# A change to a kernel

A Trainium2 kernel in raw Bass. Each change is traced through the code before it is run; then its result is given, and at the end why.

## The inputs

From the reference program:

~~~python
kernel_name = 'mk_adj_ffn_d1_adj_r2_c386f8'
~~~

The reference program's inputs, by name, type and shape:

~~~text
x: float32 [64, 128, 128]
adj: int32 [64, 128, 128]
L0_gnn_weight: float32 [3, 128, 128]
L0_gnn_w_ih: float32 [384, 128]
L0_gnn_w_hh: float32 [384, 128]
L0_gnn_b_ih: float32 [384]
L0_gnn_b_hh: float32 [384]
L0_ffn_W1: float32 [128, 512]
L0_ffn_b1: float32 [512]
L0_ffn_Wg: float32 [512, 8]
L0_ffn_bg: float32 [8]
L0_ffn_Wd: float32 [8, 512, 128]
L0_ffn_bd: float32 [8, 128]
~~~

## The kernel

This version passes the check below. Parts that the changes do not touch are left out, as marked.

~~~python
import concourse.bass as bass
from concourse import mybir
from contextlib import ExitStack
fp32 = mybir.dt.float32
f32r = mybir.dt.float32r
bf16 = mybir.dt.bfloat16
i32 = mybir.dt.int32
u32 = mybir.dt.uint32
ALU = mybir.AluOpType
ACT = mybir.ActivationFunctionType
AX = mybir.AxisListType
P = 128
GR = 4
NT = GR * P
LAYERS = 3
QUAD = 4
UNITS = QUAD * LAYERS
def build(nc, x, adj, W, w_ih, w_hh, b_ih, b_hh, W1, b1, Wg, bg, Wd, bd, out):
    GRAPHS = x.shape[0]
    GROUPS = GRAPHS // GR
    QUADS = GROUPS // QUAD
    TOK = GRAPHS * P
    HID = W1.shape[1]
    KC = HID // P
    CT = P // KC
    E = Wd.shape[0]
    EPS = 1e-5
    REGION = TOK + P
    ROW = P + 4
    MEAN, RSTD, PROB, TOKEN = P, P + 1, P + 2, P + 3
    SLOTS = (TOK + E * (P - 1)) // P
    SGROUPS = -(-SLOTS // GR)
    FINE = SGROUPS - 3
    RING = 6
    NOBODY = 1 << 20
    EARLY = 8
    ACT_ROWS = 3
    EARLY_SG = (EARLY * GR - E + 1) // GR
    EARLY_SLOTS = EARLY_SG * GR
    LATE_SLOTS = SLOTS - EARLY_SLOTS
    h_out = out.rearrange("a n c -> (a n) c")
    sorted_rows = nc.dram_tensor("sorted_rows", ((E + 1) * REGION, ROW), fp32).ap()
    ctx = ExitStack()
    with ctx:
        def sb(name, shape, dt=fp32):
            return ctx.enter_context(nc.sbuf_tensor(name, shape, dt))
        def sem(name):
            return ctx.enter_context(nc.semaphore(name))
        ident = sb("ident", [P, P])
        half = sb("half", [P, QUAD * GR])
        before = sb("before", [P, P], bf16)
# ... lines 52 to 62 left out
        bd_bc = sb("bd_bc", [P, E * P])
# ... lines 64 to 69 left out
        A = sb("A", [P, QUAD, NT], f32r)
        hT = sb("hT", [P, QUAD, NT])
        hT_hi, hT_lo = sb("hT_hi", [P, QUAD, NT], f32r), sb("hT_lo", [P, QUAD, NT], f32r)
        hn_hi, hn_lo = sb("hn_hi", [P, 2, NT], f32r), sb("hn_lo", [P, 2, NT], f32r)
# ... lines 74 to 77 left out
        xn = sb("xn", [P, QUAD, NT])
# ... lines 79 to 83 left out
        lg4 = sb("lg4", [P, 2, GR, E])
# ... lines 85 to 107 left out
        tables = sb("tables", [1, 3, P], i32)
# ... lines 109 to 112 left out
        HT = adj_f[:, 0:2 * KC * NT].rearrange("p (b k n) -> p b k n", b=2, k=KC)
        rows = adj_f[:, 2 * KC * NT:2 * KC * NT + RING * GR * ROW].rearrange(
            "p (b s r) -> p b s r", b=RING, s=GR)
        home = sb("home", [P, SGROUPS, GR], u32)
        yb = r_sb[:, :, :].rearrange("p b (s c) -> p b s c", s=GR)
        yo = cand[:, :, :].rearrange("p b (s c) -> p b s c", s=GR)
        bank = [ctx.enter_context(nc.psum_tensor(f"bank{i}", [P, NT], fp32)) for i in range(8)]
        pR, pZ, pGH, pGI, pAG, pT, pF, pX = bank
        WF = (pGI, pF, pX)
        LG = (pX, pAG)
# ... lines 123 to 135 left out
        aghi_ok, r_ok, z_ok, n_ok, hnhi_ok, hthi_ok, h0_ok, h0hi_ok, x0hi_ok = (
            sem(n) for n in ("aghi_ok", "r_ok", "z_ok", "n_ok", "hnhi_ok", "hthi_ok", "h0_ok", "h0hi_ok", "x0hi_ok"))
# ... lines 138 to 141 left out
        diff_ok, zd_ok, htlo_ok, x0lo_ok, x0lo_first = (
            sem(n) for n in ("diff_ok", "zd_ok", "htlo_ok", "x0lo_ok", "x0lo_first"))
        g_bn, g_mv, g_rstd, g_xn, g_t, g_xhi, g_xlo, g_w1, g_h, g_lg, g_lgT = (
            sem("g_" + n) for n in ("bn", "mv", "rstd", "xn", "t", "xhi", "xlo", "w1", "h", "lg", "lgT"))
        g_dve, g_sh, g_oh, g_th, g_rk, g_prob, g_pos, g_out, g_pdve, g_place, g_base = (
            sem("g_" + n) for n in ("dve", "sh", "oh", "th", "rk", "prob", "pos", "out", "pdve", "place", "base"))
        g_xn_act, g_shift = sem("g_xn_act"), sem("g_shift")
        g_tok, g_nw, g_lg4 = sem("g_tok"), sem("g_nw"), sem("g_lg4")
# ... lines 150 to 152 left out
        e_in, e_xn, e_t, e_xhi, e_xlo, e_w1, e_h, e_y, e_yb, e_yo, e_out = (
            sem("e_" + n) for n in ("in", "xn", "t", "xhi", "xlo", "w1", "h", "y", "yb", "yo", "out"))
        e_home = sem("e_home")
        e_out = [e_out, sem("e_out_odd")]
        e_in = [e_in] + [sem(f"e_in{n}") for n in range(1, RING)]
        def hold(eng, s, value):
            if not isinstance(value, int) or value > 0:
                eng.wait_ge(s, value)
        def places(engine, row, sg, top):
            _, found = nc.values_load_multi_w_load_instructions(row[0:1, sg * GR:sg * GR + slots(sg)], engines=(engine,),
                                                                min_val=0, max_val=top)
            return found
        def settle(eng):
            eng.sem_inc(passed, 1)
        UN = UNITS * QUADS
        KINDS = {"all": (0, 1, 2), "first": (0,), "later": (1, 2), "inner": (0, 1), "last": (2,)}
        def layer(u):
            return (u % UNITS) // QUAD
        def exists(u):
            return 0 <= u < UN
        def first(u):
            return exists(u) and layer(u) == 0
        def made(kind, u):
            return sum(1 for v in range(u + 1) if layer(v) in KINDS[kind])
        def group(u):
            return (u // UNITS) * QUAD + u % QUAD
        def graph0(u):
            return group(u) * GR
        def ahead(s):
            return (3, 3, 2, 1, 3) if s < 3 else (9, 8, 5, 2, 2)
        STATS, SCALE, NORMAL, SPLIT, EDGES = range(5)
        EARLY_STATS = GROUPS - QUAD
        GATE_STATS = 3 + UNITS
        def before_gate(g):
            return GATE_STATS + (g // QUAD) * UNITS + (g % QUAD) * 2
        FIRST_STEPS = 3
        RETIRE = (9, 12, 15)
        ACT_UNITS = 2
        FFN_WEIGHTS = UN - 9
        GATE_ROWS = UN - 7
        def landed(n, ways):
            return (n // ways + 1) * (GR * 16)
        def inside(s, n):
            return 0 <= s < n
        FFN_LOADS = 16 * 6
        def slots(sg):
            return min(GR, SLOTS - sg * GR)
        def cols(sg):
            return slots(sg) * P
        def sent(half):
            return sum(slots(sg) for sg in range(SGROUPS) if sg % 2 == half)
        block = ctx.enter_context(nc.Block())
        @block.sync
        def _(sp):
            xv = x.rearrange("g n c -> n g c")
            av = adj.rearrange("g s t -> s g t")
            def load_x(g):
                sp.dma_start(xres[:, g * GR:(g + 1) * GR, :], xv[:, g * GR:(g + 1) * GR, :]).then_inc(x_in[g % 2], 16)
            def load_adj(g):
                sp.dma_start(adj_i[:, g * GR:(g + 1) * GR, :], av[:, g * GR:(g + 1) * GR, :]).then_inc(adj_in[g % 2], 16)
            load_x(0)
            sp.dma_start(wraw[:, 3:6, :], w_hh.rearrange("(g p) e -> p g e", p=P)).then_inc(hh_in, 16)
            load_adj(0)
            for g in range(1, GROUPS):
                if g >= 2:
                    sp.wait_ge(x_in[g % 2], g // 2 * 16)
                    sp.wait_ge(adj_in[g % 2], g // 2 * 16)
                load_x(g)
                load_adj(g)
            sp.dma_start(w1raw[:], W1[:, :]).then_inc(ffn_in, 16)
            sp.dma_start(wd_sb[:].rearrange("p (e k c) -> p e k c", e=E, k=KC),
                         Wd.rearrange("e (k p) c -> p e k c", p=P)).then_inc(ffn_in, 16)
            sp.wait_ge(padded, 1)
            sp.dma_start(wg_sb[:, :, 0:E], Wg.rearrange("(k p) e -> p k e", p=P)).then_inc(ffn_in, 16)
            sp.dma_start(b1c[:], b1.rearrange("(k p) -> p k", p=P), allow_slow_non_contiguous=True).then_inc(ffn_in, 16)
            sp.dma_start(bd_bc[:], bd.rearrange("e c -> (e c)").partition_broadcast(P)).then_inc(ffn_in, 16)
            sp.dma_start(bg_bc[:], bg.partition_broadcast(P)).then_inc(ffn_in, 16)
            sp.wait_ge(c_gp, 8)
            sp.dma_start(sorted_rows[E * REGION:E * REGION + P, :], padrow[:]).then_inc(pad_ok, 16)
            def load_rows(sg):
                start = places(mybir.EngineType.SP, row_tab, sg, E * REGION)
                if sg >= RING:
                    sp.wait_ge(e_yo, (sg - RING + 1) * GR)
                for j in range(slots(sg)):
                    sp.dma_start(rows[:, sg % RING, j, :], sorted_rows[bass.ds(start[j], P), :]).then_inc(
                        e_in[sg % RING], 16)
            sp.wait_ge(tab_ok, 1)
            sp.wait_ge(g_early, EARLY * GR * 16)
            for sg in range(RING):
                load_rows(sg)
            sp.wait_ge(t_ends, 1)
            for e in range(E):
                end = sp.value_load(pad_tab[0:1, e:e + 1], min_val=e * REGION, max_val=e * REGION + TOK)
                sp.dma_start(sorted_rows[bass.ds(end, P), :], padrow[:]).then_inc(pad_ok, 16)
            for sg in range(RING, EARLY_SG):
                load_rows(sg)
            sp.wait_ge(tab_ok, 2)
            sp.wait_ge(g_late, (GROUPS - EARLY) * GR * 16)
            sp.wait_ge(pad_ok, (E + 1) * 16)
            for sg in range(EARLY_SG, SGROUPS):
                load_rows(sg)
            sp.wait_ge(e_out[0], sent(0) * 16)
            sp.wait_ge(e_out[1], sent(1) * 16)
        @block.gpsimd
        def _(pool):
# ... lines 258 to 260 left out
            nc.gpsimd.memset(oh[:, :, GR, :], 0.0).then_inc(c_msk, 1)
            pool.wait_ge(c_id, 1)
            nc.gpsimd.affine_select(out=ident[:], in_=ident[:], compare_op=ALU.not_equal, fill=1.0, base=0,
                                    pattern=[[-1, P]], channel_multiplier=1).then_inc(c_id, 1)
            pool.wait_ge(c_msk, 2)
            nc.gpsimd.affine_select(out=before[:], in_=ones[:], compare_op=ALU.is_gt, fill=0.0, base=0,
                                    pattern=[[1, P]], channel_multiplier=-1).then_inc(c_msk, 1)
# ... lines 268 to 274 left out
            nc.gpsimd.memset(padrow[:, TOKEN:ROW], float(NOBODY)).then_inc(c_gp, 1)
            pool.wait_ge(c_gp, 8)
            nc.gpsimd.memset(used[:, E:E + 1], 0.0).then_inc(t_zero, 1)
            def first_rows_low(u):
                hold(pool, x0hi_ok, made("first", u))
                nc.gpsimd.tensor_tensor(hn_lo[:, u % 2, :], xn[:, u % QUAD, :],
                                        hn_hi[:, u % 2, :].bitcast(fp32), ALU.subtract).then_inc(x0lo_ok, 1)
            def old_state(u):
                g, b = u % QUAD, u % 2
                hold(pool, n_ok, made("all", u))
                nc.gpsimd.tensor_tensor(diff[:, b, :], hT[:, g, :], n_sb[:, b, :], ALU.subtract).then_inc(diff_ok, 1)
                hold(pool, diff_ok, made("all", u))
                nc.gpsimd.tensor_tensor(diff[:, b, :], z_sb[:, g, :], diff[:, b, :], ALU.mult).then_inc(zd_ok, 1)
            def first_step(s):
                if s == 0:
                    first_rows_low(1)
                    row_scale(2)
                if s == 1:
                    row_scale(3)
                    first_rows_low(2)
                    old_state(0)
                if s == 2:
                    first_rows_low(3)
                    old_state(1)
                    state_low(0)
            def state_low(u):
                hold(pool, hthi_ok, made("inner", u))
                nc.gpsimd.tensor_tensor(hT_lo[:, u % QUAD, :], hT[:, u % QUAD, :], hT_hi[:, u % QUAD, :].bitcast(fp32),
                                        ALU.subtract).then_inc(htlo_ok, 1)
            def step_gnn(s):
                if first(s + 1):
# ... lines 306 to 316 left out
            def row_scale(u):
                var = mv[:, u % QUAD, :, 1]
                hold(pool, mv_ok, made("first", u))
                nc.gpsimd.tensor_scalar(var, var, EPS, None, ALU.add).then_inc(var_ok, 1)
                if u >= ACT_UNITS:
                    nc.gpsimd.tensor_scalar(shift_by[:, u % QUAD, :], mv[:, u % QUAD, :, 0], -1.0, None,
                                            ALU.mult).then_inc(shift_ok, 1)
                hold(pool, var_ok, made("first", u))
                nc.gpsimd.tensor_tensor(var, var, half[:, 0:GR], ALU.pow).then_inc(rstd_ok, 1)
                if u >= ACT_UNITS:
                    pool.wait_ge(shift_ok, 2 * (made("first", u) - ACT_UNITS) - 1)
                    pool.wait_ge(rstd_ok, made("first", u))
                    nc.gpsimd.tensor_tensor(shift_by[:, u % QUAD, :], shift_by[:, u % QUAD, :], var,
                                            ALU.mult).then_inc(shift_ok, 1)
            def row_scales(batch):
                var = xrow[:, batch * QUAD * GR:(batch + 1) * QUAD * GR, RSTD]
                pool.wait_ge(g_mv, (batch + 1) * QUAD)
                nc.gpsimd.tensor_scalar(var, var, EPS, None, ALU.add).then_inc(g_nw, 1)
                pool.wait_ge(g_nw, batch + 1)
                nc.gpsimd.tensor_tensor(var, var, half[:], ALU.pow).then_inc(g_rstd, 1)
                which = slice(batch * QUAD * GR, (batch + 1) * QUAD * GR)
                nc.gpsimd.tensor_scalar(gshift[:, which], xrow[:, which, MEAN], -1.0, None, ALU.mult).then_inc(g_shift, 1)
                pool.wait_ge(g_rstd, batch + 1)
                pool.wait_ge(g_shift, 2 * batch + 1)
                nc.gpsimd.tensor_tensor(gshift[:, which], gshift[:, which], var, ALU.mult).then_inc(g_shift, 1)
            def gate_step(s):
                g = s - 3
                if s == 3:
                    row_scales(QUADS - 1)
                if inside(g, GROUPS):
                    if g == 0:
                        pool.wait_ge(g_tok, 1)
                    pool.wait_ge(g_prob, g + 1)
                    pool.wait_ge(g_pos, g + 1)
                    settle(pool)
                    for j in range(GR):
                        nc.gpsimd.indirect_dma_start(
                            out=sorted_rows, out_offset=bass.IndirectOffsetOnAxis(ap=pos[:, g, j:j + 1], axis=0),
                            in_=xrow[:, g * GR + j, :], in_offset=None).then_inc(g_early if g < EARLY else g_late, 16)
            def step(s):
                if inside(s - 1, SGROUPS):
                    b = (s - 1) % 2
                    pool.wait_ge(e_home, s)
                    for j in range(slots(s - 1)):
                        pool.wait_ge(e_yo, (s - 1) * GR + j + 1)
                        settle(pool)
                        nc.gpsimd.indirect_dma_start(
                            out=h_out, out_offset=bass.IndirectOffsetOnAxis(
                                ap=home[:, s - 1, j:j + 1], axis=0),
                            in_=yo[:, b, j, :], in_offset=None, bounds_check=TOK - 1, oob_is_err=False).then_inc(e_out[b], 16)
            row_scale(0)
            row_scale(1)
            for s in range(FIRST_STEPS):
                first_step(s)
            for s in range(FIRST_STEPS, UN + 1):
# ... lines 372 to 379 left out
        def _(pe):
            def three(o, w_hi, w_lo, x_hi, x_lo, start, stop):
                nc.tensor.matmul(o, w_hi, x_hi, start=start, stop=False)
                nc.tensor.matmul(o, w_hi, x_lo, start=False, stop=False)
                return nc.tensor.matmul(o, w_lo, x_hi, start=False, stop=stop)
            def weight_turned(k, o, done):
                for j in range(3):
                    last = nc.tensor.transpose(o[:, j * P:(j + 1) * P], wraw[:, 3 * k + j, :], ident[:])
                last.then_inc(done, 1)
            def fused(l):
                nc.tensor.matmul(WF[l][:, 0:3 * P], wT[:, 3 + l, :], wT[:, 0:3, :].rearrange("p g e -> p (g e)"),
                                 start=True, stop=True).then_inc(wf_ps, 1)
            def unit_turned(u):
                if layer(u) == 0:
                    hold(pe, xn_ok, made("first", u))
                    src = xn
                else:
                    hold(pe, h_ok, made("all", u - 4))
                    src = hT
                hold(pe, h0_ok, made("first", u - 1))
                for j in range(GR):
                    last = nc.tensor.transpose(pT[:, j * P:(j + 1) * P], src[:, u % QUAD, j * P:(j + 1) * P], ident[:])
                last.then_inc(t_ps, 1)
            def neighbours(u):
                if layer(u) == 0:
                    hold(pe, adj_ok, made("first", u))
                    hold(pe, x0hi_ok, made("first", u))
                    pe.wait_ge(x0lo_ok, made("first", u) - 1) if u else pe.wait_ge(x0lo_first, 1)
                else:
                    hold(pe, hnhi_ok, made("later", u))
                    hold(pe, hnlo_ok, made("later", u))
                for j in range(GR):
                    c = slice(j * P, (j + 1) * P)
                    nc.tensor.matmul(pAG[:, c], hn_hi[:, u % 2, c], A[:, u % QUAD, c], start=True, stop=False)
                    last = nc.tensor.matmul(pAG[:, c], hn_lo[:, u % 2, c], A[:, u % QUAD, c], start=False, stop=True)
                last.then_inc(ag_ps, 1)
            def rehearse(count):
                for _ in range(count):
                    nc.tensor.matmul(pAG[:], blank[:, 0:P], blank[:], start=True, stop=True)
            def opening():
                pe.wait_ge(blank_ok, 1)
                rehearse(11)
                pe.wait_ge(c_id, 2)
                pe.wait_ge(hh_in, 16)
                weight_turned(1, pZ, hh_tr)
                pe.wait_ge(ih_in, 16)
                weight_turned(0, pR, ih_tr)
                pe.wait_ge(wl_in, 16)
                weight_turned(2, pGH, wl_tr)
                rehearse(4)
                unit_turned(0)
                pe.wait_ge(wt_sb, 2)
                fused(0)
                neighbours(0)
                pe.wait_ge(whi_done, 1)
                pe.wait_ge(wlo_done, 1)
# ... lines 436 to 484 left out
            def turned(g):
                pe.wait_ge(g_xn_act, g + 1)
                if g >= ACT_ROWS:
                    pe.wait_ge(g_xn, g - ACT_ROWS + 1)
                if g == EARLY + 5:
                    pe.wait_ge(tab_ok, 1)
                hold(pe, g_xlo, g)
                for j in range(GR):
                    last = nc.tensor.transpose(pT[:, j * P:(j + 1) * P], xn[:, g % 4, j * P:(j + 1) * P], ident[:])
                last.then_inc(g_t, 1)
            HB = (pR, pZ, pGH, pGI)
            def hidden(xb, chunks, done, n=NT):
                for k in chunks:
                    w = slice(k * P, (k + 1) * P)
                    three(HB[k][:, 0:n], w1_hi[:, w], w1_lo[:, w], hT_hi[:, xb, 0:n], hT_lo[:, xb, 0:n],
                          start=True, stop=True).then_inc(done, 1)
# ... lines 501 to 552 left out
            def table(n):
                pe.wait_ge(t_made, n * 3)
                if n == 1:
                    pe.wait_ge(g_xlo, EARLY + 5)
                else:
                    pe.wait_ge(e_xlo, 4)
                for k in range(3):
                    last = nc.tensor.matmul(pT[0:1, k * P:(k + 1) * P], tab[:, k:k + 1], ident[:],
                                            start=True, stop=True)
                last.then_inc(tab_ps, 1)
            def rows_ready(sg):
                pe.wait_ge(e_xhi, sg + 1)
                pe.wait_ge(e_xlo, sg + 1)
                hold(pe, e_h, sg * KC)
            def turned_rows(sg):
                pe.wait_ge(e_xn, sg * GR + slots(sg))
                if sg == 4:
                    pe.wait_ge(tab_ok, 2)
                for j in range(slots(sg)):
                    last = nc.tensor.transpose(pT[:, j * P:(j + 1) * P], xn[:, sg % 2, j * P:(j + 1) * P], ident[:])
                last.then_inc(e_t, 1)
            held = []
            def weights_at(sg):
                if sg == 0:
                    pe.wait_ge(tab_ok, 1)
                if sg == EARLY_SG:
                    pe.wait_ge(tab_ok, 2)
                return places(mybir.EngineType.PE, wd_tab, sg, (E - 1) * KC * P)
            def expert(sg, j, o, at):
                for k in range(KC):
                    last = nc.tensor.matmul(o, HT[:, sg % 2, k, j * P:(j + 1) * P], wd_sb[:, bass.ds(at + k * P, P)],
                                            start=(k == 0), stop=(k == KC - 1))
                return last
            def slot_alone(sg, j, at):
                n = sg * GR + j
                hold(pe, e_yb, n - 2 if n >= FINE * GR + 3 else FINE * GR)
                expert(sg, j, YB[(n - FINE * GR) % 3][:, 0:P], at[j]).then_inc(e_y, 1)
            YB = (pF, pX, pAG)
            def step(s):
                if inside(s, SGROUPS):
                    rows_ready(s)
                    hidden(s % 2, (0, 1), e_w1)
                    at = weights_at(s - 1)
                    hidden(s % 2, (2, 3), e_w1)
                    if s == SGROUPS - 2:
                        held.append(weights_at(s))
                if inside(s + 1, SGROUPS):
                    turned_rows(s + 1)
                if inside(s - 1, SGROUPS):
                    o = (pX, pAG)[(s - 1) % 2]
                    if s - 1 < 2:
                        pe.wait_ge(g_lgT, GROUPS - 1 + (s - 1))
                    pe.wait_ge(e_h, s * KC)
                    if s - 1 < FINE:
                        hold(pe, e_yb, (s - 2) * GR)
                        for j in range(GR):
                            last = expert(s - 1, j, o[:, j * P:(j + 1) * P], at[j])
                        last.then_inc(e_y, GR)
                    else:
                        for j in range(GR):
                            slot_alone(s - 1, j, at)
# ... lines 614 to 647 left out
        def _(act):
# ... lines 649 to 652 left out
            def fused_high(l):
                act.wait_ge(wf_ps, l + 1)
                nc.scalar.activation(wf_hi[:, l, :], WF[l][:, 0:3 * P], ACT.Copy).then_inc(whi_done, 1)
            def opening():
                act.wait_ge(blank_ok, 1)
                nc.scalar.activation(wake[:], blank[:, 0:1], ACT.Sigmoid)
                act.wait_ge(hh_tr, 1)
                nc.scalar.activation(whh_hi[:], pZ[:, 0:3 * P], ACT.Copy).then_inc(whi_done, 1)
                act.wait_ge(ih_tr, 1)
                nc.scalar.activation(wT[:, 0:3, :].rearrange("p g e -> p (g e)"), pR[:, 0:3 * P], ACT.Copy).then_inc(wt_sb, 1)
                act.wait_ge(wl_tr, 1)
                nc.scalar.activation(wT[:, 3:6, :].rearrange("p g e -> p (g e)"), pGH[:, 0:3 * P], ACT.Copy).then_inc(wt_sb, 1)
                rows_high(0)
                act.wait_ge(t_ps, 1)
                nc.scalar.activation(hT_hi[:, 0, :], pT[:], ACT.Copy).then_inc(h0hi_ok, 1)
                fused_high(0)
                act.wait_ge(h0lo_ok, 1)
                nc.scalar.activation(hT[:, 0, :], pT[:], ACT.Copy).then_inc(h0_ok, 1)
            def new_state(u):
                hold(act, cand_ok, made("all", u))
                nc.scalar.activation(n_sb[:, u % 2, :], cand[:, u % 2, :], ACT.Tanh, bias=bi[:, 2:3]).then_inc(n_ok, 1)
            def normalise(u):
                act.wait_ge(shift_ok, 2 * (made("first", u) - ACT_UNITS))
                for j in range(GR):
                    last = nc.scalar.activation(xn[:, u % QUAD, j * P:(j + 1) * P], xres[:, graph0(u) + j, :], ACT.Identity,
                                                bias=shift_by[:, u % QUAD, j:j + 1], scale=mv[:, u % QUAD, j, 1:2])
                last.then_inc(xn_ok, 1)
            def gate_rows(g, part):
                act.wait_ge(g_shift, 2 * (g // QUAD + 1))
                for j in (2 * part, 2 * part + 1):
                    at = g * GR + j
                    last = nc.scalar.activation(xn[:, g % 4, j * P:(j + 1) * P], xres[:, at, :], ACT.Identity,
                                                bias=gshift[:, at:at + 1], scale=xrow[:, at, RSTD:PROB])
                if part == 1 or g >= ACT_ROWS:
                    last.then_inc(g_xn_act, 1)
            def rows_high(u):
                hold(act, xn_ok, made("first", u))
                nc.scalar.activation(hn_hi[:, u % 2, :], xn[:, u % QUAD, :], ACT.Copy).then_inc(x0hi_ok, 1)
            def rows_turned_high(u):
                hold(act, t_ps, made("all", u))
                nc.scalar.activation(hT_hi[:, u % QUAD, :], pT[:], ACT.Copy).then_inc(h0hi_ok, 1)
            def reset(u):
                hold(act, r_ps, made("all", u))
                nc.scalar.activation(r_sb[:, u % 2, :], pR[:], ACT.Sigmoid, bias=bsum[:, 0:1]).then_inc(r_ok, 1)
            def update(u):
                hold(act, z_ps, made("all", u))
                nc.scalar.activation(z_sb[:, u % QUAD, :], pZ[:], ACT.Sigmoid, bias=bsum[:, 1:2]).then_inc(z_ok, 1)
# ... lines 700 to 749 left out
            def turned_high(g):
                act.wait_ge(g_t, g + 1)
                nc.scalar.activation(hT_hi[:, g % 2, :], pT[:], ACT.Copy).then_inc(g_xhi, 1)
            def gelus(hb, s, chunks, ready, done, n=NT):
                for k in chunks:
                    hold(act, ready, s * KC + k + 1)
                    nc.scalar.activation(HT[:, hb, k, 0:n], HB[k][:, 0:n], ACT.Gelu, bias=b1c[:, k:k + 1]).then_inc(done, 1)
            HB = (pR, pZ, pGH, pGI)
# ... lines 758 to 782 left out
            def expert_high(sg):
                n = cols(sg)
                act.wait_ge(e_t, sg + 1)
                nc.scalar.activation(hT_hi[:, sg % 2, 0:n], pT[:, 0:n], ACT.Copy).then_inc(e_xhi, 1)
            def step(s):
                hold(act, e_y, (s - 1) * GR)
                gelus(s % 2, s, range(KC), e_w1, e_h, cols(s))
                if inside(s + 1, SGROUPS):
                    expert_high(s + 1)
# ... lines 792 to 799 left out
        def _(dve):
# ... lines 801 to 804 left out
            def row_stats(u, part):
                dve.wait_ge(x_in[group(u) % 2], (group(u) // 2 + 1) * 16)
                for j in part:
                    last = nc.vector.bn_stats(stats[:, u % QUAD, j, :], xres[:, graph0(u) + j, :])
                if part[-1] == GR - 1:
                    last.then_inc(bn_ok, 1)
            def row_moments(u):
                dve.wait_ge(bn_ok, made("first", u))
                for j in range(GR):
                    last = nc.vector.bn_aggr(mv[:, u % QUAD, j, :], stats[:, u % QUAD, j, :])
                last.then_inc(mv_ok, 1)
            def normalise(u, j):
                return stt(xn[:, u % QUAD, j * P:(j + 1) * P], xres[:, graph0(u) + j, :], mv[:, u % QUAD, j, 0:1],
                           mv[:, u % QUAD, j, 1:2].to_broadcast([P, P]), ALU.subtract, ALU.mult)
            def gate_stats(g, j):
                return nc.vector.bn_stats(gstats[:, g % 2, j, :], xres[:, g * GR + j, :])
            def gate_measured(g):
                dve.wait_ge(x1_ok, g + 1)
                for j in range(GR):
                    last = gate_stats(g, j)
                last.then_inc(g_bn, 1)
                gate_moments(g)
            def gate_moments(g):
                dve.wait_ge(g_bn, g + 1)
                for j in range(GR):
                    last = nc.vector.bn_aggr(xrow[:, g * GR + j, MEAN:PROB], gstats[:, g % 2, j, :])
                last.then_inc(g_mv, 1)
            def gate_normal(g, j):
                at = g * GR + j
                return stt(xn[:, g % 4, j * P:(j + 1) * P], xres[:, at, :], xrow[:, at, MEAN:RSTD],
                           xrow[:, at, RSTD:PROB].to_broadcast([P, P]), ALU.subtract, ALU.mult)
            def turned_low(g):
                dve.wait_ge(g_xhi, g + 1)
                tt(hT_lo[:, g % 2, :], pT[:], hT_hi[:, g % 2, :].bitcast(fp32), ALU.subtract).then_inc(g_xlo, 1)
            def adjacency(u):
                dve.wait_ge(adj_in[group(u) % 2], (group(u) // 2 + 1) * 16)
                ts(A[:, u % QUAD, :].rearrange("p (g n) -> p g n", g=GR),
                   adj_i[:, graph0(u):graph0(u) + GR, :], 0, None, ALU.not_equal).then_inc(adj_ok, 1)
            def first_rows_low(u):
                dve.wait_ge(h0hi_ok, made("first", u))
                tt(hT_lo[:, u % QUAD, :], pT[:], hT_hi[:, u % QUAD, :].bitcast(fp32), ALU.subtract).then_inc(h0lo_ok, 1)
            def fused_low(l):
                dve.wait_ge(whi_done, l + 2)
                tt(wf_lo[:, l, :], WF[l][:, 0:3 * P], wf_hi[:, l, :].bitcast(fp32), ALU.subtract).then_inc(wlo_done, 1)
            def opening():
                row_stats(0, range(GR))
                row_moments(0)
                normal_rows(0)
                adjacency(0)
                dve.wait_ge(x0hi_ok, 1)
                tt(hn_lo[:, 0, :], xn[:, 0, :], hn_hi[:, 0, :].bitcast(fp32), ALU.subtract).then_inc(x0lo_first, 1)
                dve.wait_ge(whi_done, 1)
                tt(whh_lo[:], pZ[:, 0:3 * P], whh_hi[:].bitcast(fp32), ALU.subtract).then_inc(wlo_done, 1)
                first_rows_low(0)
                fused_low(0)
                row_stats(1, range(GR))
                row_moments(1)
            def first_step(s):
                u = s + 1
                neighbours_low(s)
                if s == 0:
                    adjacency(1)
                    dve.wait_ge(b_in, 32)
                    tt(bsum[:], bi[:], bh[:], ALU.add).then_inc(c_dv, 1)
                    row_stats(2, (0, 1))
                    normal_rows(1)
                if s == 1:
                    row_stats(3, range(GR))
                    row_moments(3)
                    adjacency(2)
                if s == 2:
                    adjacency(3)
                reset(s)
                candidate(s)
                if s == 0:
                    row_stats(2, (2, 3))
                    row_moments(2)
                first_rows_low(u)
                if s == 1:
                    fused_low(1)
# ... lines 885 to 887 left out
            def neighbours_low(u):
                hold(dve, aghi_ok, made("all", u))
                tt(ag_lo[:, u % 2, :], pAG[:], ag_hi[:, u % 2, :].bitcast(fp32), ALU.subtract).then_inc(aglo_ok, 1)
            def reset(u):
                hold(dve, r_ok, made("all", u))
                stt(cand[:, u % 2, :], pGH[:], bh[:, 2:3], r_sb[:, u % 2, :], ALU.add, ALU.mult).then_inc(rhn_ok, 1)
            def candidate(u):
                hold(dve, in_ps, made("all", u))
                hold(dve, rhn_ok, made("all", u))
                tt(cand[:, u % 2, :], pGI[:], cand[:, u % 2, :], ALU.add).then_inc(cand_ok, 1)
            def state(u):
                hold(dve, zd_ok, made("all", u))
                tt(hT[:, u % QUAD, :], n_sb[:, u % 2, :], diff[:, u % 2, :], ALU.add).then_inc(h_ok, 1)
            def normal_rows(u):
                dve.wait_ge(rstd_ok, made("first", u))
                for j in range(GR):
                    last = normalise(u, j)
                last.then_inc(xn_ok, 1)
            def step_gnn(s):
                look = ahead(s)
                measured, edges = s + look[STATS], s + look[EDGES]
                def residual(u):
                    hold(dve, f_ps, made("last", u))
                    gx = xres[:, graph0(u):graph0(u) + GR, :]
                    tt(gx, pF[:].rearrange("p (g n) -> p g n", g=GR), gx, ALU.add).then_inc(x1_ok, 1)
                def rows_low(u):
                    if layer(u) == 0:
                        hold(dve, h0hi_ok, made("first", u))
                        tt(hT_lo[:, u % QUAD, :], pT[:], hT_hi[:, u % QUAD, :].bitcast(fp32), ALU.subtract).then_inc(h0lo_ok, 1)
                    else:
                        hold(dve, hnhi_ok, made("later", u))
                        tt(hn_lo[:, u % 2, :], pT[:], hn_hi[:, u % 2, :].bitcast(fp32), ALU.subtract).then_inc(hnlo_ok, 1)
# ... lines 920 to 949 left out
            def between(s):
# ... lines 951 to 954 left out
                if w == 0:
                    nc.vector.tensor_copy(rev[:].rearrange("p g e -> p (g e)"), iot[:]).then_inc(tb, 1)
                    ts(tri[:], tri_i[:], 0.0, None, ALU.is_ge).then_inc(t_ch, 1)
                if w == 1:
                    dve.wait_ge(w1_hi_done, 1)
                    tt(w1_lo[:], w1raw[:], w1_hi[:].bitcast(fp32), ALU.subtract).then_inc(w1_lo_done, 1)
                if w == 2:
                    nc.vector.tensor_copy(slot[:], slot_i[:]).then_inc(t_ch, 1)
                    ts(ecap[:], ecap_i[:], float(REGION), None, ALU.mult).then_inc(tb, 1)
                    ts(base[:], ecap_i[:], float(REGION), None, ALU.mult).then_inc(tb, 1)
                if w == 5:
                    nc.vector.tensor_copy(xrow[:, :, TOKEN], ids[:]).then_inc(g_tok, 1)
            ROUTE, PLACE, SOFT = 3, 3, 4
            def gate_step(s):
# ... lines 969 to 981 left out
                    gate_measured(GROUPS - 3)
                if s == 1:
                    gate_measured(GROUPS - 2)
                if route:
                    dve.wait_ge(g_lg, s - 1)
                    nc.vector.transpose(lgT[:, b, :, :].rearrange("p g c -> p (g c)"), LG[b][:, 0:P]).then_inc(g_lgT, 1)
                if route and not place:
                    dve.wait_ge(g_lgT, s - 1)
                    tt(lg, lgT[:, b, :, 0:E], bg_bc[:].unsqueeze(1).to_broadcast([P, GR, E]), ALU.add).then_inc(g_lg4, 1)
                    dve.wait_ge(g_lg4, s - 1)
                    red(mx[:, b, :], lg, AX.X, ALU.max).then_inc(g_dve, 1)
                if place:
                    dve.wait_ge(g_rk, s - 2)
                    tt(rk[:, d, :, :], pF[:, 0:GR * E].rearrange("p (g e) -> p g e", g=GR),
                       base[:].unsqueeze(1).to_broadcast([P, GR, E]), ALU.add).then_inc(g_place, 1)
                if route and place:
                    dve.wait_ge(g_lgT, s - 1)
                    tt(lg, lgT[:, b, :, 0:E], bg_bc[:].unsqueeze(1).to_broadcast([P, GR, E]), ALU.add).then_inc(g_lg4, 1)
                if route and place:
                    dve.wait_ge(g_lg4, s - 1)
                    red(mx[:, b, :], lg, AX.X, ALU.max).then_inc(g_dve, 1)
                if stat:
                    gate_stats(measured, 0)
                if route:
                    dve.wait_ge(g_dve, n + 1)
                    tt(sh[:, b, :, :], lg, mx[:, b, :].unsqueeze(2).to_broadcast([P, GR, E]),
                       ALU.subtract).then_inc(g_sh, 1)
                if place:
                    dve.wait_ge(g_place, m + 1)
                    tt(base[:], pF[:, GR * E:(GR + 1) * E], base[:], ALU.add).then_inc(g_base, 1)
                    tt(rk[:, d, :, :], rk[:, d, :, :], oh[:, d, 0:GR, :], ALU.mult).then_inc(g_place, 1)
                if stat:
                    gate_stats(measured, 1)
                if route:
                    dve.wait_ge(g_sh, s - 1)
                    stt(mt[:, b, :, :], sh[:, b, :, :], 0.0, rev[:], ALU.is_ge, ALU.mult).then_inc(g_dve, 1)
                if place:
                    dve.wait_ge(g_place, m + 2)
# ... lines 1020 to 1064 left out
            def tabled(first, count, nth):
                dve.wait_ge(tab_ps, nth)
                nc.vector.tensor_copy(tables[:, :, first:first + count],
                                      pT[0:1, 0:3 * P].rearrange("o (k p) -> o k p", k=3)[:, :, 0:count]).then_inc(tab_ok, 1)
# ... lines 1069 to 1084 left out
            def full_blocks_placed():
# ... lines 1086 to 1101 left out
                tt(shift[:], used[:, 1:E + 1], used[:, 0:E], ALU.subtract).then_inc(t_used, 1)
                ts(first_used[:], used[:, 0:1], float(P), None, ALU.mult).then_inc(t_used, 1)
                dve.wait_ge(t_used, 3)
                ts(shift[:], shift[:], float(P), None, ALU.mult).then_inc(t_used, 1)
            def rest():
                nc.vector.tensor_copy(pad_tab[:], base[0:1, :]).then_inc(t_ends, 1)
                tt(nf[:], base[:], ecap[:], ALU.subtract).then_inc(t_late, 1)
                dve.wait_ge(t_late, 1)
                ts(ni[:], nf[:], float(P - 1), None, ALU.add).then_inc(t_late, 1)
                dve.wait_ge(t_late, 2)
                ts(ni[:], ni[:], 7, None, ALU.arith_shift_right).then_inc(t_late, 1)
                dve.wait_ge(t_late, 3)
                nc.vector.tensor_copy(nf[:], ni[:]).then_inc(t_late, 1)
                dve.wait_ge(t_late, 4)
                tt(nblk[:], nf[:], used[:, 0:E], ALU.subtract).then_inc(t_late, 1)
                dve.wait_ge(t_late, 5)
                tt(cumt[:], tri[:], nblk[:].unsqueeze(1).to_broadcast([P, E, E]), ALU.mult).then_inc(t_late, 1)
                ts(skip[:], nblk[:], float(-P), float(REGION), ALU.mult, ALU.add).then_inc(t_late, 1)
                dve.wait_ge(t_late, 7)
                dve.wait_ge(t_used, 5)
                red(cum[:], cumt[:], AX.X, ALU.add).then_inc(t_late, 1)
                tt(skip[:], skip[:], shift[:], ALU.add).then_inc(t_late, 1)
                dve.wait_ge(t_late, 9)
                ts(le[:], cum[:], slot[:, 0:1], None, ALU.is_le).then_inc(t_late, 1)
                dve.wait_ge(t_late, 10)
                red(esum[:], le[:], AX.X, ALU.add).then_inc(t_late, 1)
                tt(cum[:], le[:], skip[:], ALU.mult).then_inc(t_late, 1)
                dve.wait_ge(t_late, 12)
                red(rsum[:], cum[:], AX.X, ALU.add).then_inc(t_late, 1)
                ts(tab[:, 1:2], esum[:], float(E - 1), float(KC * P), ALU.min, ALU.mult).then_inc(t_made, 1)
                ts(tab[:, 2:3], esum[:], float(E - 1), float(P), ALU.min, ALU.mult).then_inc(t_made, 1)
                dve.wait_ge(t_late, 13)
                stt(rsum[:], slot[:], float(P), rsum[:], ALU.mult, ALU.add).then_inc(t_late, 1)
                dve.wait_ge(t_late, 14)
                ts(tab[:, 0:1], rsum[:], first_used[:, 0:1], float(E * REGION), ALU.add, ALU.min).then_inc(t_made, 1)
            def split_rows(sg):
                n = cols(sg)
                dve.wait_ge(e_xhi, sg + 1)
                tt(hT_lo[:, sg % 2, 0:n], pT[:, 0:n], hT_hi[:, sg % 2, 0:n].bitcast(fp32), ALU.subtract).then_inc(e_xlo, 1)
            def rows_normal(sg):
                b, r = sg % 2, sg % RING
                dve.wait_ge(e_in[r], landed(sg, RING) - (GR - slots(sg)) * 16)
                hold(dve, e_t, sg - 1)
                for j in range(slots(sg)):
                    ts(xn[:, b, j * P:(j + 1) * P], rows[:, r, j, 0:P], rows[:, r, j, MEAN:MEAN + 1],
                       rows[:, r, j, RSTD:RSTD + 1], ALU.subtract, ALU.mult).then_inc(e_xn, 1)
            def step(s):
                fine = s - 1 >= FINE
                if inside(s + 1, SGROUPS) and not fine:
                    split_rows(s + 1)
                if inside(s + 2, SGROUPS):
                    rows_normal(s + 2)
                if inside(s - 1, SGROUPS):
                    b, r = (s - 1) % 2, (s - 1) % RING
                    o = (pX, pAG)[b]
                    if s >= 3:
                        dve.wait_ge(e_out[b], landed(s - 3, 2))
                    if s - 1 == 0:
                        dve.wait_ge(tab_ok, 1)
                    if s - 1 == EARLY_SG:
                        dve.wait_ge(tab_ok, 2)
                    at = places(mybir.EngineType.DVE, bd_tab, s - 1, (E - 1) * P)
                    nc.vector.tensor_copy(home[:, s - 1, 0:slots(s - 1)], rows[:, r, 0:slots(s - 1), TOKEN]).then_inc(e_home, 1)
                    def product(j, y):
                        tt(yb[:, b, j, :], y, bd_bc[:, bass.ds(at[j], P)], ALU.add).then_inc(e_yb, 1)
                    def result(j):
                        dve.wait_ge(e_yb, (s - 1) * GR + j + 1)
                        stt(yo[:, b, j, :], yb[:, b, j, :], rows[:, r, j, PROB:PROB + 1], rows[:, r, j, 0:P],
                            ALU.mult, ALU.add).then_inc(e_yo, 1)
                    if fine:
                        for j in range(slots(s - 1)):
                            n = (s - 1) * GR + j
                            dve.wait_ge(e_y, n + 1)
                            product(j, YB[(n - FINE * GR) % 3][:, 0:P])
                            result(j)
                            if j == 0 and inside(s + 1, SGROUPS):
                                split_rows(s + 1)
                    else:
                        dve.wait_ge(e_y, s * GR)
                        product(0, o[:, 0:P])
                        for j in range(1, GR):
                            product(j, o[:, j * P:(j + 1) * P])
                            result(j - 1)
                        result(GR - 1)
            YB = (pF, pX, pAG)
            opening()
            for s in range(FIRST_STEPS):
                first_step(s)
            for s in range(FIRST_STEPS, UN):
                step_gnn(s)
            for s in range(3):
                step_gnn(UN + s)
                gate_step(s)
# ... lines 1195 to 1214 left out
_INS = ['x', 'adj', 'L0_gnn_weight', 'L0_gnn_w_ih', 'L0_gnn_w_hh', 'L0_gnn_b_ih', 'L0_gnn_b_hh',
        'L0_ffn_W1', 'L0_ffn_b1', 'L0_ffn_Wg', 'L0_ffn_bg', 'L0_ffn_Wd', 'L0_ffn_bd']
def kernel(**inputs):
# ... lines 1218 to 1223 left out
    for name in _INS:
        a = _np.ascontiguousarray(inputs[name])
        arrays[f"in_{name}_dram"] = a
        args.append(nc.dram_tensor(f"in_{name}_dram", a.shape, _mybir.dt.from_np(a.dtype), kind="ExternalInput").ap())
    shape = inputs['x'].shape
    args.append(nc.dram_tensor("out_0_dram", shape, _mybir.dt.float32, kind="ExternalOutput").ap())
# ... lines 1230 to 1233 left out
~~~

## The check

Each version is built for the chip and then run in the instruction-level simulator with its race detector on. The run must end, and the outputs must be finite and agree with the reference within bounds. A version can fail by a data race, a semaphore race, a deadlock, NaN or inf, wrong values, a read of memory that it has not written, or a refusal by the build. The simulator fills memory that was never written with NaN and refuses most reads of bytes that still belong to an earlier tile. The race detector takes semaphore waits and drains, with what follows from them, as order. Queue order serves between TensorE's matmuls and transposes, except in the row-tile case below; on another engine it does not order a compute instruction's write after an earlier compute instruction's read, whatever the distance. It also counts as data races, when nothing orders them, two engines on one PSUM bank and 32-partition quadrant, reads included; two matmuls from different row tiles of one tiling mode into one bank and quadrant; and two Pool instructions in which different Q7 cores both read or both write the same 16 partitions, the cores being counted from each operand's start partition. A wait on an engine's compute instruction covers its earlier compute instructions. Most reads of SBUF or PSUM bytes last written under another tensor's name are refused, padding included.

## Change 1, to the kernel above

~~~diff
--- before.py
+++ after.py
@@ -988,7 +988,7 @@
                 if route and not place:
                     dve.wait_ge(g_lgT, s - 1)
                     tt(lg, lgT[:, b, :, 0:E], bg_bc[:].unsqueeze(1).to_broadcast([P, GR, E]), ALU.add).then_inc(g_lg4, 1)
-                    dve.wait_ge(g_lg4, s - 1)
+                    pass
                     red(mx[:, b, :], lg, AX.X, ALU.max).then_inc(g_dve, 1)
                 if place:
                     dve.wait_ge(g_rk, s - 2)
@@ -998,7 +998,7 @@
                     dve.wait_ge(g_lgT, s - 1)
                     tt(lg, lgT[:, b, :, 0:E], bg_bc[:].unsqueeze(1).to_broadcast([P, GR, E]), ALU.add).then_inc(g_lg4, 1)
                 if route and place:
-                    dve.wait_ge(g_lg4, s - 1)
+                    pass
                     red(mx[:, b, :], lg, AX.X, ALU.max).then_inc(g_dve, 1)
                 if stat:
                     gate_stats(measured, 0)
~~~

### Trace

1. Hunk one, in `gate_step` of the Vector block, branch `route and not place`: `dve.wait_ge(g_lg4, s - 1)` becomes `pass`, between the `tt` that writes `lg` and the `red` that reads `lg` into `mx[:, b, :]`. Hunk two, branch `route and place`: the same wait before the same `red` becomes `pass`. Touched: buffer `lg4` (`[P, 2, GR, E]`, fp32, SBUF), `mx`, semaphore `g_lg4`. No shape, bank or index changes.

2. What `lg` names. The line that binds it is among the lines left out of `gate_step` (969 to 981). The declaration `lg4 = sb("lg4", [P, 2, GR, E])` and the unpacked use `tt(lg, lgT[:, b, :, 0:E], ...)` with `red(mx[:, b, :], lg, AX.X, ALU.max)` show that the writer and the reader use the same Python name in the same trip, with no rebinding between them in the printed lines. So the bytes written by `tt` are exactly those read by `red`.

3. First route trip. `ROUTE, PLACE, SOFT = 3, 3, 4` stands just above; the waits `g_lg >= s - 1`, `g_lgT >= s - 1` suggest that n = s - 2 and that the first route trip is s = 2, where the count is 1. On that trip the order on the Vector queue is: transpose incrementing `g_lgT` to 1; `wait_ge(g_lgT, 1)`; `tt(lg, ...)` incrementing `g_lg4` to 1; formerly `wait_ge(g_lg4, 1)`; `red` reading `lg`. The former wait matched the increment of the `tt` directly in front. The constant ROUTE = 3 does not match s = 2; its use lies in hidden lines, yet the edge is the same for any trip, since each trip increments once.

4. Does another wait stand between `tt` and `red`? In the branch `route and not place`, the two are now adjacent. In the branch pair `route and place`, the second block begins with `pass` and then `red`; the `if place` work (`wait_ge(g_rk, s - 2)` and the `rk` add) comes before the `tt`, not after it. The remaining order would have to come from `g_lgT`, `g_rk` or an earlier wait, all issued before the `tt`; none can cover it.

5. Could same-engine order close this? Question: does the Vector queue, strict FIFO with a DRAIN after each op, make the read see the write? The Trainium skill, in its VectorE page on perf modes, states that the DRAIN is not a data-visibility fence and that a same-engine read-after-write needs a semaphore: a tile's tail read by the next op was measured stale. The check takes waits and drains as order, and queue order serves only between TensorE instructions. The held-instruction model also gives nothing to rely on here: both operands begin at the same partition, and a hold is no semaphore wait.

6. A middle trip, say s = 5 with route and place: `g_lgT >= 4`, `tt(lg)` raises `g_lg4` to 4, `red` reads `lg` at once. The same pair is bare. The last trip is alike, with `g_lg4` reaching its final count.

7. Later readers. `tt(sh[:, b, :, :], lg, mx...)` follows `dve.wait_ge(g_dve, n + 1)`. `red` completing means earlier Vector instructions are covered, by the rule that a wait on an instruction covers its earlier ones. So the `sh` read of `lg` is ordered after the `tt`; only `red` is exposed.

8. Other duties of the removed wait. Its completion also covered the `lgT` transpose, but `g_lgT` waits cover that. `g_lg4` keeps its increments and now has no printed waiter; here, where only the Vector `tt` raises it, this semaphore without waiters breaks nothing by itself, cannot deadlock, and creates no ambiguous wait. `pass` leaves both blocks syntactically valid, so the build sees a legal kernel. On values: a simulator executing in queue order may well yield correct numbers, and the first write to `lg4` could otherwise leave `red` on NaN, but the unordered pair is reported as such.

9. Forecast. The first exposed pair is met on the first route trip: the write of `lg` by `tt` and the read of `lg` by `red`, both on the Vector engine, with nothing between. It is present on every schedule. Stale or NaN data would be consequences behind it. The version is forecast to fail with a data race on `lg4`.

Verdict before the run: it fails with a data race (chance of passing: 3 in 100).

### Result

The version failed with a data race.

~~~text
RaceCondition: Single-core race (core 0)
READ(lg4) without proper synchronization with prior op WRITE(lg4) which is DVE instruction #551, but this READ is only synchronized with DVE instructions through #550.
Prior Instruction I-10336 : DVE TensorTensor wait:S[g_lgT]>=1 out=[dt.float32@lg4_set:[[64, 128], [1, 32]]] in=[dt.float32@lgT_set:[[256, 128], [32, 4], [1, 8]], dt.float32@bg_bc_set:[[8, 128], [0, 4], [1, 8]]] op=AluOpType.add  update:S[g_lg4]++1
Current Instruction I-10337 : DVE TensorReduce out=[dt.float32@mx_set:[[8, 128], [1, 4]]] in=[dt.float32@lg4_set:[[64, 128], [8, 4], [1, 8]]] op=AluOpType.max axis=AxisListType.X  update:S[g_dve]++1
~~~

## Why change 1 failed

Another version passed the same check. Against the failing version (the hunks that bear on the fault; 10 others are left out):

~~~diff
--- before.py
+++ after.py
@@ -988,7 +1001,7 @@
                 if route and not place:
                     dve.wait_ge(g_lgT, s - 1)
                     tt(lg, lgT[:, b, :, 0:E], bg_bc[:].unsqueeze(1).to_broadcast([P, GR, E]), ALU.add).then_inc(g_lg4, 1)
-                    pass
+                    dve.wait_ge(g_lg4, s - 1)
                     red(mx[:, b, :], lg, AX.X, ALU.max).then_inc(g_dve, 1)
                 if place:
                     dve.wait_ge(g_rk, s - 2)
@@ -998,7 +1011,7 @@
                     dve.wait_ge(g_lgT, s - 1)
                     tt(lg, lgT[:, b, :, 0:E], bg_bc[:].unsqueeze(1).to_broadcast([P, GR, E]), ALU.add).then_inc(g_lg4, 1)
                 if route and place:
-                    pass
+                    dve.wait_ge(g_lg4, s - 1)
                     red(mx[:, b, :], lg, AX.X, ALU.max).then_inc(g_dve, 1)
                 if stat:
                     gate_stats(measured, 0)
~~~

The message names the pair: I-10336, the `tt(lg, ...)` that writes `lg4`, and I-10337, the `red(mx[:, b, :], lg, ...)` that reads it. I-10336 waits for `g_lgT` >= 1, which is `s - 1` with s = 2, and raises `g_lg4`. I-10337 carries no wait. The write is DVE instruction #551 and the read is ordered only through #550. The removed `dve.wait_ge(g_lg4, s - 1)` was exactly that missing edge, and it protected the pair in the passing kernel.

The two printed hunks put the wait back in both branches. `red` then starts only after the `tt` has completed, which is a cure and not a silenced check.

The deciding rule is in the message, in the check's statement that waits and drains give order while queue order serves between TensorE instructions, and in the Trainium skill's VectorE page: the DRAIN does not make a same-engine read-after-write safe. That page measured a next op reading stale data on trn2 with no semaphore between, so a chip can be harmed too. This `tt` and `red` pair itself was not run on a chip.

The trace in hindsight. The forecast was right. Step 4, finding the two ops adjacent, and step 5, the read-after-write rule, decided it.

Step 3's "n = s - 2" is an unsupported guess: n is bound in left-out lines. `g_dve` rises at least twice per trip, by `red` and by `stt(mt...)`, so on the second route trip a wait for n + 1 = 2 would be met by the first trip's `stt` and leave the `sh` read of `mx` unordered after `red`, which the passing kernel rules out. Step 7's ordering of the `sh` read rests on that hidden n.

The first-trip value s = 2 is confirmed by the printed `g_lgT` >= 1. Step 8's doubt about values stays open, since the run stopped at the race. No step on the deciding pair is false.

To carry over. When a wait between two adjacent VectorE instructions is removed, check whether the second reads what the first wrote and whether any other wait covers that write; queue order and the DRAIN do not.
